# A change to a kernel

A Trainium2 kernel in raw Bass. Each change is traced through the code before it is run; then its result is given, and at the end why.

## The inputs

From the reference program:

~~~python
kernel_name = 'mk_seq_preln_d1_jaxref_r8_f6f91c'
~~~

The reference program's inputs, by name, type and shape:

~~~text
L0_attn_x: float32 [16, 256, 128]
L0_attn_Wd_q_w: float32 [128, 64]
L0_attn_Wd_q_b: float32 [64]
L0_attn_Wu_q_w: float32 [64, 128]
L0_attn_Wu_q_b: float32 [128]
L0_attn_Wq_r_w: float32 [64, 128]
L0_attn_Wq_r_b: float32 [128]
L0_attn_Wk_r_w: float32 [128, 128]
L0_attn_Wk_r_b: float32 [128]
L0_attn_Wd_kv_w: float32 [128, 64]
L0_attn_Wd_kv_b: float32 [64]
L0_attn_Wu_k_w: float32 [64, 128]
L0_attn_Wu_k_b: float32 [128]
L0_attn_Wu_v_w: float32 [64, 128]
L0_attn_Wu_v_b: float32 [128]
L0_attn_Wo_w: float32 [128, 128]
L0_attn_Wo_b: float32 [128]
L0_ffn_gate_w: float32 [128, 24]
L0_ffn_gate_b: float32 [24]
L0_ffn_w1: float32 [24, 128, 512]
L0_ffn_b1: float32 [24, 512]
L0_ffn_w2: float32 [24, 512, 128]
L0_ffn_b2: float32 [24, 128]
~~~

## The kernel

This version passes the check below. Parts that the changes do not touch are left out, as marked.

~~~python
from contextlib import ExitStack
import numpy as np
import concourse.bass as bass
from concourse import mybir
F32 = mybir.dt.float32
BF16 = mybir.dt.bfloat16
U32 = mybir.dt.uint32
I32 = mybir.dt.int32
ALU = mybir.AluOpType
ACT = mybir.ActivationFunctionType
AX = mybir.AxisListType
P = 128
NB, S, D = 16, 256, 128
H, HD = 16, 8
DQ = 64
NE, DF, TOPK = 24, 512, 2
FC = DF // P
QT = S // P
T = NB * S
NT = T // P
NG = 4
NQ = H // NG
NP = 3
VW = 32
KR = NP * NP * HD
SCALE = float(H + 2 * DQ) ** -0.5
EPS = 1e-5
REG = T + P
ROWW = D + 4
TILES = (TOPK * T + NE * (P - 1)) // P
# ... lines 31 to 38 stand in the diff
C_EXP = C_SIN + 2 * S
# ... lines 40 to 46 stand in the diff
W_O = W_KR + 2 * P
# ... lines 48 to 57 left out
def shape_constants():
# ... lines 59 to 70 left out
    for i in range(2):
        c[:, C_COS + i * S:C_COS + (i + 1) * S] = cos
        c[:, C_SIN + i * S:C_SIN + (i + 1) * S] = sin
    c[:, C_EXP:C_EXP + NE] = np.arange(NE)
# ... lines 75 to 80 stand in the diff
    return (TOPK * (P * t + p) + k).astype(np.uint32).reshape(P, NT * TOPK)
def build(nc, x_in, w_in, r_in, b2_in, w1_in, w2_in, c_in, rows_in, out):
    with ExitStack() as ctx:
        def sb(name, shape, dt=F32):
            return ctx.enter_context(nc.sbuf_tensor(name, shape, dt))
        def ps(name, shape):
            return ctx.enter_context(nc.psum_tensor(name, shape, F32))
        def sem(name):
# ... lines 89 to 94 stand in the diff
        consts = sb("consts", [P, NCONST])
# ... lines 96 to 98 left out
        w2 = sb("w2", [P, NE, FC, D])
        rows = sb("rows", [P, NT, TOPK], U32)
        top_all = sb("top_all", [P, NT, TOPK])
        tri16 = sb("tri16", [P, P], BF16)
# ... lines 103 to 109 stand in the diff
        rstd1 = sb("rstd1", [P, NT])
        shift1 = sb("shift1", [P, NT])
# ... lines 112 to 121 stand in the diff
        vm = [sb(f"vm{i}", [P, QT, H, VW]) for i in range(2)]
        mx = [sb(f"mx{i}", [P, QT, NG]) for i in range(2)]
        mrest = sb("mrest", [P, QT, NG])
# ... lines 125 to 130 stand in the diff
            "p (i z h s) -> p i z h s", i=2, z=2, h=H)
# ... lines 132 to 134 left out
        mv2 = sb("mv2", [P, QT, 2])
# ... lines 136 to 142 stand in the diff
        arg8 = sb("arg8", [P, QT, 8], U32)
        argf = sb("argf", [P, QT, TOPK])
        oh = sb("oh", [P, QT * TOPK, NE])
        chosen = sb("chosen", [P, QT, NE], BF16)
        rk = [sb(f"rk{i}", [P, QT + 1, NE]) for i in range(2)]
        ohrk = sb("ohrk", [P, QT * TOPK, NE])
        posf = sb("posf", [P, QT * TOPK])
        pos = sb("pos", [P, QT * TOPK], U32)
        count = sb("count", [P, 3, NE])
        counti = sb("counti", [P, NE], I32)
# ... lines 153 to 160 stand in the diff
        tin = [sb(f"tin{i}", [P, ROWW]) for i in range(SLOTS)]
        ridx = [sb(f"ridx{i}", [P, 1], U32) for i in range(SLOTS)]
# ... lines 163 to 170 left out
        pa = ps("pa", [P, 512])
        pm = ps("pm", [P, 512])
        pb = ps("pb", [P, 512])
# ... lines 174 to 181 left out
        ident = consts[:, C_ID:C_ID + P]
        mturn = pm[0:NP * NG, 0:S]
        IN_USE = 2 * H * S // DF
        SPREAD = 16 * (NP + 1)
        HALF = H // 2
        ld_x0, ld_id, ld_c, ld_w, ld_x, ld_r, ld_w1, ld_b2, ld_w2 = (sem(n) for n in (
            "ld_x0", "ld_id", "ld_c", "ld_w", "ld_x", "ld_r", "ld_w1", "ld_b2", "ld_w2"))
        set_v, set_p, bias_st = sem("set_v"), sem("set_p"), sem("bias_st")
        id_done = sem("id_done")
# ... lines 191 to 196 stand in the diff
        max_in = [sem(f"max_in{j}") for j in range(NQ)]
        part1_done, rest_done, part2_done, part3_done = sem("part1_done"), sem("rest_done"), sem("part2_done"), sem("part3_done")
        stored_parts, neg_st = sem("stored_parts"), sem("neg_st")
        spread_in = [sem(f"spread_in{i}") for i in range(2)]
        s2_full, exp_done, pv_full, norm_st = sem("s2_full"), sem("exp_done"), sem("pv_full"), sem("norm_st")
        ln1_st, rstd1_st, xn_done, xb_done = sem("ln1_st"), sem("rstd1_st"), sem("xn_done"), sem("xb_done")
        xT_full, xT_done, ct_full, ct_done = sem("xT_full"), sem("xT_done"), sem("ct_full"), sem("ct_done")
        r1_full, r1_done, r2_full, r2_done = sem("r1_full"), sem("r1_done"), sem("r2_full"), sem("r2_done")
        turn_st, qk_full, qk_done = sem("turn_st"), sem("qk_full"), sem("qk_done")
        v_full, vst_done, v_done = sem("v_full"), sem("vst_done"), sem("v_done")
        wo_full, x2_done, ln2_st, rstd2_st, xn2_done = sem("wo_full"), sem("x2_done"), sem("ln2_st"), sem("rstd2_st"), sem("xn2_done")
        shift1_st = sem("shift1_st")
# ... lines 209 to 215 stand in the diff
        tT_full, tT_done, ridx_done, w1_done = sem("tT_full"), sem("tT_done"), sem("ridx_done"), sem("w1_done")
        h_full, gelu_done, y_full, y_done = sem("h_full"), sem("gelu_done"), sem("y_full"), sem("y_done")
        back = [sem(f"back{i}") for i in range(NT // CHUNK)]
        weighed, summed, stored = sem("weighed"), sem("summed"), sem("stored")
        final = [sem(f"final{i}") for i in range(2)]
        def wait(eng, s, value):
            if isinstance(value, int) and value <= 0:
                return
            eng.wait_ge(s, value)
        def known_count(eng, value):
            return value if isinstance(value, int) else eng.compute_val(value)
        def wait_apart(eng, s, value):
            if isinstance(value, int):
                wait(eng, s, value)
                return
            value = known_count(eng, value)
# ... lines 232 to 243 stand in the diff
            for k in range(UNROLL):
                step(0, k)
# ... lines 246 to 259 left out
        def expert_of(eng, tile):
            return eng.value_load(table[0:1, 0, bass.ds(tile.n, 1)], min_val=0, max_val=NE - 1)
        class Held:
# ... lines 263 to 269 stand in the diff
            return (b, s, q + 2) if q < 2 else (b + 1, 1 - s, q - 2)
        def leads(held, q):
# ... lines 272 to 285 stand in the diff
            xv = x_in.rearrange("p (t d) -> p t d", t=NT)
            sp.dma_start(x_all[:, 0:2 * QT, :], xv[:, 0:2 * QT, :]).then_inc(ld_x0, 16)
            sp.dma_start(consts[:, 0:C_COS], c_in[:, 0:C_COS]).then_inc(ld_id, 16)
# ... lines 289 to 317 left out
            def add_maxima(m, s, j):
                turned = known_count(sp, m * NQ + (j + 1))
                wait(sp, mt_done, turned)
                sp.dma_start(qrows[s][KR:KR + NP, NG * j:NG * j + NG, :], mrow[j % 2][:, :]).then_inc(max_in[j], 16)
            def store_weighed(b):
# ... lines 323 to 351 stand in the diff
                if known and b < 2:
# ... lines 353 to 355 left out
                if known and NB - 4 <= b < NB:
# ... lines 357 to 370 stand in the diff
                spread_rows(0, 0, half)
            store_parts(1)
            add_maxima(0, 0, 0)
            spread_rows(1, 1, 0)
# ... lines 375 to 390 stand in the diff
                    return
                first = sp.value_load(table[0:1, 1, bass.ds(t.n, 1)], min_val=0, max_val=NE * REG)
                wait(sp, ridx_done, t.n - (SLOTS - 1))
                sp.dma_start(tin[t.slot][:, :], dispatched[bass.ds(first, P), :]).then_inc(tile_in[t.slot], 16)
# ... lines 395 to 407 left out
        def _(pe):
# ... lines 409 to 445 left out
            def x_turned(b):
                wait(pe, xn_done, b + 1)
                wait(pe, vst_done, b)
                for t in range(QT):
                    mm = nc.tensor.transpose(pb[:, t * P:(t + 1) * P], xn[:, t, :], ident)
                mm.then_inc(xT_full, 1)
# ... lines 452 to 462 left out
            def values(b):
                for t in range(QT):
                    mm = nc.tensor.matmul(pb[:, t * P:(t + 1) * P], ct[:, t * P:(t + 1) * P],
                                          wts[:, W_U + 4 * P:W_U + 5 * P], start=True, stop=True)
# ... lines 467 to 481 stand in the diff
                for t in range(QT):
                    mm = nc.tensor.matmul(pa[:, t * NE:(t + 1) * NE], xn2T[:, t * P:(t + 1) * P],
                                          wts[:, W_G:W_G + NE], start=True, stop=True)
# ... lines 485 to 490 stand in the diff
                nc.tensor.matmul(pa[:, NE:w], one16[:, :], chosen[:, 0, :], start=False, stop=False, skip_group_check=True)
                nc.tensor.matmul(pa[:, w:w + NE], one16[:, :], chosen[:, 0, :], start=False, stop=False, skip_group_check=True)
                nc.tensor.matmul(pa[:, w:w + NE], one16[:, :], chosen[:, 1, :], start=False, stop=True,
                                 skip_group_check=True).then_inc(rank_full, 1)
            def step(b, s):
                held = Held(b)
                for h in range(H):
# ... lines 498 to 501 left out
                    if held.attend:
# ... lines 503 to 541 stand in the diff
                x_turned(m)
                compress(m)
                pe.wait_ge(ct_done, m + 1)
                wait(pe, r1_done, m)
# ... lines 546 to 555 left out
            compress(2)
# ... lines 557 to 563 stand in the diff
            for j in range(2):
# ... lines 565 to 571 left out
            for i in range(2):
                mm = nc.tensor.transpose(pa[0:1, i * P:(i + 1) * P], place_[:, i:i + 1], ident)
# ... lines 574 to 605 left out
        def _(act):
# ... lines 607 to 626 left out
            def take_xT(b):
                wait(act, xT_full, b + 1)
                nc.scalar.copy(xnT[:, :], pb[:, 0:S]).then_inc(xT_done, 1)
            def take_ct(b):
                wait(act, ct_full, b + 1)
                nc.scalar.activation(ct[:, :], pb[:, 0:S], ACT.Identity, bias=wts[:, W_B:W_B + 1]).then_inc(ct_done, 1)
            def take_weighted(b):
                wait(act, pv_full, (b + 1) * H)
                wait(act, weighed_st, b * 16)
                nc.scalar.copy(weighed_sb[:, :, :], pv[:, :, :]).then_inc(pv_done, 1)
            def take_values(b):
# ... lines 638 to 659 stand in the diff
            def step(b, s):
                held = Held(b)
                for h in range(H):
                    q, g = divmod(h, NG)
                    if g == 3 and turns(held, q):
                        m, _, j = turning(b, s, q)
# ... lines 666 to 691 stand in the diff
            for m in range(2):
# ... lines 693 to 698 left out
            take_ct(2)
# ... lines 700 to 706 stand in the diff
            nc.scalar.activation(warm[:, :], gtmp[:, 1, 0:1], ACT.Gelu)
            act.wait_ge(table_done, 1)
            def tile_step(turn, k):
# ... lines 710 to 714 left out
                for c in range(FC):
                    last = nc.scalar.activation(hT[t.pair][:, c, :], hps[t.pair][:, :, :].rearrange("p a s -> p (a s)")[:, c * P:(c + 1) * P],
# ... lines 717 to 728 left out
        def _(dve):
# ... lines 730 to 749 left out
            def take_rotary(b, full, turn, col, done, free, bank):
# ... lines 751 to 754 left out
                nc.vector.tensor_tensor(turn[:, :], bank[:, :], consts[:, col:col + 2 * S], ALU.mult).then_inc(done, 1)
            def take_qk(b, bank):
                wait(dve, qk_full, b + 1)
# ... lines 758 to 772 stand in the diff
                wait(dve, xb_done, b + 1)
                xs = x_all[:, bass.ds(b * QT, QT), :]
                nc.vector.tensor_tensor(xs, pa[:, 0:S].rearrange("p (t d) -> p t d", t=QT), xs, ALU.add).then_inc(x2_done, 1)
            def row_stats(b):
                wait_apart(dve, x2_done, b + 1)
                for t in range(QT):
                    nc.vector.bn_stats(st2[:, t, :], x_all[:, bass.ds(b * QT + t, 1), :].rearrange("p o d -> p (o d)")).then_inc(ln2_st, 1)
            def row_means(b):
                wait_apart(dve, ln2_st, b * 2 * QT + QT)
                for t in range(QT):
                    nc.vector.bn_aggr(mv2[:, t, :], st2[:, t, :]).then_inc(ln2_st, 1)
# ... lines 784 to 788 left out
            def best_scores(b):
                wait_apart(dve, sc_done, b + 1)
                for t in range(QT):
                    nc.vector.max(top8[:, t, :], sc[:, t, :]).then_inc(top_st, 1)
            def best_experts(b):
                wait_apart(dve, top_st, b * TOP + 2)
                for t in range(QT):
                    nc.vector.max_index(arg8[:, t, :], top8[:, t, :], sc[:, t, :]).then_inc(top_st, 1)
                nc.vector.tensor_copy(top_all[:, bass.ds(b * QT, QT), :], top8[:, :, 0:TOPK]).then_inc(top_st, 1)
            def expert_numbers(b):
                wait(dve, top_st, b * TOP + 5)
                nc.vector.tensor_copy(argf[:, :, :], arg8[:, :, 0:TOPK]).then_inc(top_st, 1)
            def mark(b):
                wait(dve, top_st, b * TOP + 6)
                nc.vector.tensor_tensor(oh[:, :, :], argf[:, :, :].rearrange("p t k -> p (t k)")[:, :, None].broadcast_to([P, QT * TOPK, NE]),
                                        consts[:, None, C_EXP:C_EXP + NE].broadcast_to([P, QT * TOPK, NE]), ALU.is_equal).then_inc(top_st, 1)
            def mark_tokens(b):
                wait(dve, top_st, (b + 1) * TOP)
                wait(dve, rank_full, b)
                ov = oh[:, :, :].rearrange("p (t k) e -> p t k e", k=TOPK)
                nc.vector.tensor_tensor(chosen[:, :, :], ov[:, :, 0, :], ov[:, :, 1, :], ALU.add).then_inc(chosen_done, 1)
            POS = 3
            def next_rows(b, s):
                wait(dve, rank_full, b + 1)
                wait(dve, rank_done, b + 1)
                nc.vector.tensor_tensor(rk[s][:, :, :], pa[:, 0:(QT + 1) * NE].rearrange("p (t e) -> p t e", e=NE),
                                        rk[1 - s][:, QT:QT + 1, :].broadcast_to([P, QT + 1, NE]), ALU.add).then_inc(rank_done, 1)
            def choose_rows(b, s):
                wait(dve, rank_done, b + 2)
                nc.vector.tensor_tensor(ohrk[:, :, :].rearrange("p (t k) e -> p t k e", k=TOPK),
                                        oh[:, :, :].rearrange("p (t k) e -> p t k e", k=TOPK),
                                        rk[s][:, 0:QT, None, :].broadcast_to([P, QT, TOPK, NE]), ALU.mult).then_inc(pos_st, 1)
            def sum_rows(b):
                wait(dve, pos_st, b * POS + 1)
                nc.vector.tensor_reduce(posf[:, :], ohrk[:, :, :], AX.X, ALU.add).then_inc(pos_st, 1)
# ... lines 824 to 912 stand in the diff
            nc.vector.memset(own_columns(0, 0, 1), 1.0).then_inc(set_v, 1)
            normalise_x(0)
            nc.vector.memset(vm[1][:, :, :, :], 0.0).then_inc(set_v, 1)
            dve.wait_ge(ld_c, 16)
# ... lines 917 to 923 stand in the diff
                c = W_B + 1 + 3 * i
                nc.vector.tensor_scalar(biasqk[:, i, :], consts[:, C_COS:C_COS + S], wts[:, c + 1:c + 2], wts[:, c:c + 1],
                                        ALU.mult, ALU.add).then_inc(bias_st, 1)
# ... lines 927 to 945 left out
            nc.vector.tensor_tensor(brow[:, R_O:R_O + D], pb[:, 0:D], brow[:, R_O:R_O + D], ALU.add).then_inc(obias_st, 1)
# ... lines 947 to 950 left out
# ... lines 951 to 956 stand in the diff
            link(nc.vector.tensor_copy(count[:, 1, :], counti[:, :]))
# ... lines 958 to 1018 left out
        def _(pool):
# ... lines 1020 to 1054 left out
            def add_out_bias(b):
                wait_apart(pool, xn_done, b + 1)
                xs = x_all[:, bass.ds(b * QT, QT), :]
                nc.gpsimd.tensor_tensor(xs, xs, brow[:, None, R_O:R_O + D].broadcast_to([P, QT, D]), ALU.add).then_inc(xb_done, 1)
# ... lines 1059 to 1066 left out
            def third_part(b):
                wait(pool, part2_done, b + 1)
                nc.gpsimd.tensor_tensor(qkp[:, :, 2, :], rest[:, :].rearrange("p (z s) -> p z s", z=2),
                                        qkp[:, :, 1, :], ALU.subtract).then_inc(part3_done, 1)
            def give_values(b, s):
                wait_apart(pool, vst_done, b + 1)
# ... lines 1073 to 1093 stand in the diff
                    deviation_x(10 * QT, NT, 6)
                if held.attend:
                    split_maxima(*turning(b, s, 0)[::2])
                if held.project:
# ... lines 1098 to 1121 stand in the diff
            nc.gpsimd.memset(powers[:, 1, :], EPS).then_inc(set_p, 1)
# ... lines 1123 to 1126 left out
            deviation_x(0, 2 * QT, 0)
# ... lines 1128 to 1134 stand in the diff
                add_biases(m)
# ... lines 1136 to 1147 left out
            for j in range(2):
# ... lines 1149 to 1154 stand in the diff
                    return
# ... lines 1156 to 1186 left out
    w2 = a["ffn_w2"].reshape(NE, FC, P, D).transpose(2, 0, 1, 3).reshape(P, NE * FC * D)
# ... lines 1188 to 1197 left out
~~~

## The check

Each version is built for the chip and then run in the instruction-level simulator with its race detector on. The run must end, and the outputs must be finite and agree with the reference within bounds. A version can fail by a data race, a semaphore race, a deadlock, NaN or inf, wrong values, a read of memory that it has not written, or a refusal by the build. The simulator fills memory that was never written with NaN and refuses most reads of bytes that still belong to an earlier tile. The race detector takes semaphore waits and drains, with what follows from them, as order. Queue order serves between TensorE's matmuls and transposes, except in the row-tile case below; on another engine it does not order a compute instruction's write after an earlier compute instruction's read, whatever the distance. It also counts as data races, when nothing orders them, two engines on one PSUM bank and 32-partition quadrant, reads included; two matmuls from different row tiles of one tiling mode into one bank and quadrant; and two Pool instructions in which different Q7 cores both read or both write the same 16 partitions, the cores being counted from each operand's start partition. A wait on an engine's compute instruction covers its earlier compute instructions. Most reads of SBUF or PSUM bytes last written under another tensor's name are refused, padding included.

## Change 1, to the kernel above

~~~diff
--- before.py
+++ after.py
@@ -31,8 +31,8 @@
 UNROLL, SLOTS = 8, 8
 TILES = -(-TILES // UNROLL) * UNROLL
 CHUNK = 4
-PADR = 1 + QT
-PLAN = 13
+PADR = 16
+PADDED, PLAN = 4, 17
 C_ID, C_TRI, C_ONE = 0, P, 2 * P
 C_COS = 3 * P
 C_SIN = C_COS + 2 * S
@@ -40,7 +40,9 @@
 C_BASE = C_EXP + NE
 C_PART = C_BASE + NE
 C_PAD = C_PART + 1
-NCONST = C_PAD + 1
+C_OWN = C_PAD + 1
+C_STEP = C_OWN + 2 * NE
+NCONST = C_STEP + 2
 W_D = 0
 W_U = W_D + P
 W_KR = W_U + 5 * P
@@ -75,6 +77,11 @@
     c[:, C_BASE:C_BASE + NE] = np.arange(NE) * REG
     c[:, C_PART] = p
     c[:, C_PAD] = TOPK * T
+    for i in range(2):
+        n = i * P + p
+        own, left = n * PADR // P, n - NE * P // PADR
+        c[:, C_OWN + i * NE:C_OWN + (i + 1) * NE] = ROWW * (own[:, None] == np.arange(NE))
+        c[:, C_STEP + i] = ROWW * np.where(left < 0, n * PADR % P, NE * REG + PADR * left)
     return c
 def result_rows():
     p, t, k = np.ogrid[0:P, 0:NT, 0:TOPK]
@@ -89,6 +96,7 @@
             return ctx.enter_context(nc.semaphore(name))
         dispatched = nc.dram_tensor("dispatched", ((NE + 1) * REG, ROWW), F32, kind="Internal").ap()
         weighed_out = nc.dram_tensor("weighed_out", (2, P, S), F32, kind="Internal").ap()
+        inverse_out = nc.dram_tensor("inverse_out", (H, S), F32, kind="Internal").ap()
         parts_out = nc.dram_tensor("parts_out", (2, NP, D * S), BF16, kind="Internal").ap()
         results = nc.dram_tensor("results", (TOPK * T, D), F32, kind="Internal").ap()
         x_all = sb("x_all", [P, NT, D])
@@ -103,7 +111,9 @@
         one16 = sb("one16", [P, P], BF16)
         ident16 = sb("ident16", [P, P], BF16)
         powers = sb("powers", [P, 3, NT])
-        biasqk = sb("biasqk", [P, 2, S])
+        work = sb("work", [P, 10 * S])
+        turn1, turn2, qk, rest, biasqk = (work[:, 2 * S * i:2 * S * (i + 1)] for i in range(5))
+        biasqk = biasqk.rearrange("p (i s) -> p i s", i=2)
         st1 = sb("st1", [P, NT, 6])
         mv1 = sb("mv1", [P, NT, 2])
         ve1 = sb("ve1", [P, NT])
@@ -112,10 +122,6 @@
         xn = sb("xn", [P, QT, D])
         xnT = sb("xnT", [P, S])
         ct = sb("ct", [P, S])
-        turn1 = sb("turn1", [P, 2 * S])
-        turn2 = sb("turn2", [P, 2 * S])
-        qk = sb("qk", [P, 2 * S])
-        rest = sb("rest", [P, 2 * S])
         weighed_sb = sb("weighed_sb", [P, 2, S])
         qkp = sb("qkp", [P, 2, NP, S], BF16)
         vst = sb("vst", [P, QT, D])
@@ -125,6 +131,7 @@
         mxp = [sb(f"mxp{i}", [P, QT, NP, NG], BF16) for i in range(2)]
         mrow = [sb(f"mrow{i}", [NP * NG, S], BF16) for i in range(2)]
         pr = [sb(f"pr{i}", [P, NG, QT, S]) for i in range(2)]
+        few = sb("few", [P, H * S // P])
         sums = sb("sums", [P, S])
         outT = sb("outT", [P, S])
         spread = w2[:, :, :, :].rearrange("p e c d -> p (e c d)")[:, 0:2 * H * S].bitcast(BF16).rearrange(
@@ -136,7 +143,7 @@
         ve2 = sb("ve2", [P, QT])
         rstd2 = sb("rstd2", [P, QT])
         shift2 = sb("shift2", [P, QT])
-        pay = sb("pay", [P, QT, TOPK, ROWW])
+        pay = [sb(f"pay{i}", [P, QT, TOPK, ROWW]) for i in range(2)]
         xn2T = sb("xn2T", [P, S])
         sc = sb("sc", [P, QT, NE])
         top8 = sb("top8", [P, QT, 8])
@@ -153,8 +160,10 @@
         past = sb("past", [P, 2, NE])
         place_ = sb("place_", [P, 4])
         table = sb("table", [1, 2, P], I32)
-        ends = sb("ends", [1, NE], I32)
-        padt = qkp[:, :, :, :].rearrange("p z i s -> p (z i s)")[:, 0:2 * PADR * ROWW].bitcast(F32).rearrange("p (k w) -> p k w", k=PADR)
+        own_ends = sb("own_ends", [P, 2, NE])
+        firsts = sb("firsts", [P, 2, 2])
+        pad_rows = sb("pad_rows", [P, 2], U32)
+        padt = work[:, 0:PADR * ROWW].rearrange("p (k w) -> p k w", k=PADR)
         warm = sb("warm", [P, 1])
         gates = sb("gates", [P, NT, TOPK])
         gtmp = sb("gtmp", [P, 2, NT])
@@ -191,6 +200,7 @@
         pad_st = sem("pad_st")
         s1_full, max_done, split_st, split_done = sem("s1_full"), sem("max_done"), sem("split_st"), sem("split_done")
         weighed_st, nums_in, sums_in, shift_st = sem("weighed_st"), sem("nums_in"), sem("sums_in"), sem("shift_st")
+        few_in, inv_out = sem("few_in"), sem("inv_out")
         obias_full, obias_st = sem("obias_full"), sem("obias_st")
         mt_full, mt_done = sem("mt_full"), sem("mt_done")
         inv_st, pv_done = sem("inv_st"), sem("pv_done")
@@ -209,7 +219,7 @@
         x2T_full, x2T_done, gate_full, sc_done = sem("x2T_full"), sem("x2T_done"), sem("gate_full"), sem("sc_done")
         top_st, chosen_done, rank_full, rank_done = sem("top_st"), sem("chosen_done"), sem("rank_full"), sem("rank_done")
         pos_st, idx_done, sent = sem("pos_st"), sem("idx_done"), sem("sent")
-        plan_st, table_full, table_done, pads_out, ends_done = sem("plan_st"), sem("table_full"), sem("table_done"), sem("pads_out"), sem("ends_done")
+        plan_st, table_full, table_done, pads_out = sem("plan_st"), sem("table_full"), sem("table_done"), sem("pads_out")
         gate_st, gexp_done = sem("gate_st"), sem("gexp_done")
         tile_in = [sem(f"tile_in{i}") for i in range(SLOTS)]
         tile_out = [sem(f"tile_out{i}") for i in range(SLOTS)]
@@ -232,12 +242,12 @@
             eng.wait_ge(ld_c, 16)
             eng.wait_ge(s, value)
         def pipeline(eng, step):
-            step(0, 0)
-            step(1, 1)
-            with eng.Fori(0, (NB - 6) // 2) as i:
+            for b in range(4):
+                step(b, b % 2)
+            with eng.Fori(0, (NB - 8) // 2) as i:
                 for odd in range(2):
-                    step(i * 2 + (2 + odd), odd)
-            for b in range(NB - 4, NB + 2):
+                    step(i * 2 + (4 + odd), odd)
+            for b in range(NB - 4, NB + 4):
                 step(b, b % 2)
         def tile_pipeline(eng, step):
             turns = TILES // UNROLL
@@ -263,7 +273,7 @@
             def __init__(self, b):
                 known = isinstance(b, int)
                 self.attend, self.lead, self.project, self.prepare = (not known or b + i < NB for i in range(4))
-                self.route, self.send = (not known or 0 <= b - i < NB for i in (1, 2))
+                self.weigh, self.mix, self.route, self.send = (not known or 0 <= b - i < NB for i in (1, 2, 3, 4))
         def leading(b, s, q):
             return (b, s, q + 3) if q < 1 else (b + 1, 1 - s, q - 1)
         def turning(b, s, q):
@@ -272,14 +282,6 @@
             return held.attend if q < 1 else held.lead
         def turns(held, q):
             return held.attend if q < 2 else held.lead
-        SP_PADS = NE // 2
-        def pad(eng, first, last):
-            eng.wait_ge(ends_done, 1)
-            with eng.Fori(0, (last - first) // 4) as i:
-                for k in range(4):
-                    end = eng.value_load(ends[0:1, bass.ds(i * 4 + (first + k), 1)], min_val=0, max_val=NE * REG - PADR * P)
-                    eng.dma_start(dispatched[bass.ds(end, PADR * P), :].rearrange("(p k) w -> p k w", p=P),
-                                  padt).then_inc(pads_out, 16)
         block = ctx.enter_context(nc.Block())
         @block.sync
         def _(sp):
@@ -323,29 +325,39 @@
                 done, read = known_count(sp, b + 1), known_count(sp, b * 16)
                 wait(sp, pv_done, done)
                 wait(sp, nums_in, read)
+                wait(sp, few_in, read)
+                sp.dma_start(weighed_out.rearrange("r p s -> p r s"), weighed_sb[:, :, :]).then_inc(weighed_st, 16)
+            def weighed_rows():
+                return weighed_out.rearrange("r (c i x) s -> (r c i) (x s)", c=NG, i=2)
+            def load_few(b):
+                stores, stored_inv = known_count(sp, (b + 1) * 16), known_count(sp, b * 16)
+                wait(sp, weighed_st, stores)
+                wait(sp, inv_out, stored_inv)
+                sp.dma_start(few[:, :], weighed_rows()[:, 0:S].rearrange("n (k w) -> n k w", k=HD)).then_inc(few_in, 16)
+            def store_inverse(b):
+                done, read = known_count(sp, b + 1), known_count(sp, b * 16)
+                wait(sp, inv_st, done)
                 wait(sp, sums_in, read)
-                sp.dma_start(weighed_out.rearrange("r p s -> p r s"), weighed_sb[:, :, :]).then_inc(weighed_st, 16)
+                sp.dma_start(inverse_out.rearrange("n (k w) -> n k w", k=HD), few[:, :]).then_inc(inv_out, 16)
             def load_weighed(b):
                 stores, used = known_count(sp, (b + 1) * 16), known_count(sp, b)
                 wait(sp, weighed_st, stores)
+                wait(sp, wo_full, used)
+                sp.dma_start(outT[:, :], weighed_rows()[:, S:(HD + 1) * S]).then_inc(nums_in, 16)
+                wait(sp, inv_out, stores)
                 wait(sp, norm_st, used)
-                rows_out = weighed_out.rearrange("r (c i x) s -> (r c i) (x s)", c=NG, i=2)
-                sp.dma_start(sums[:, :], rows_out[:, None, 0:S].broadcast_to([H, HD, S])).then_inc(sums_in, 16)
-                wait(sp, wo_full, used)
-                sp.dma_start(outT[:, :], rows_out[:, S:(HD + 1) * S]).then_inc(nums_in, 16)
+                sp.dma_start(sums[:, :], inverse_out[:, None, :].broadcast_to([H, HD, S])).then_inc(sums_in, 16)
             def step(b, s):
                 held = Held(b)
                 known = isinstance(b, int)
                 if held.lead and not (known and b == 0):
                     spread_rows(b + 1, 1 - s, 1)
-                if held.route:
+                if held.weigh:
                     store_weighed(b - 1)
                 if held.attend:
                     add_maxima(*turning(b, s, 0))
-                if held.route:
-                    load_weighed(b - 1)
-                if held.attend:
-                    add_maxima(*turning(b, s, 1))
+                if held.weigh:
+                    load_few(b - 1)
                 if held.project and not (known and b < 2):
                     e = (b - 2) * (NE // (NB - 4))
                     sp.dma_start(w1[:, bass.ds(e, NE // (NB - 4)), 0:DF], w1v[:, bass.ds(e, NE // (NB - 4)), :]).then_inc(ld_w1, 16)
@@ -357,14 +369,26 @@
                     n = (NE - IN_USE) // 4
                     e = IN_USE + n * (b - (NB - 4))
                     sp.dma_start(w2[:, e:e + n, :, :], w2v[:, e:e + n, :, :]).then_inc(ld_w2, 16)
+                if held.attend:
+                    add_maxima(*turning(b, s, 1))
+                if held.weigh:
+                    store_inverse(b - 1)
                 if held.project:
                     store_parts(b + 2)
                 if held.lead:
                     add_maxima(*turning(b, s, 2))
+                if held.weigh:
+                    load_weighed(b - 1)
+                if known and b == NB:
+                    second_weights(0, IN_USE)
                 if held.project:
                     spread_rows(b + 2, s, 0)
                 if held.lead:
                     add_maxima(*turning(b, s, 3))
+            def second_weights(first, last):
+                sp.wait_ge(s2_full, NB * H)
+                for e in range(first, last, 4):
+                    sp.dma_start(w2[:, e:e + 4, :, :], w2v[:, e:e + 4, :, :]).then_inc(ld_w2, 16)
             sp.wait_ge(neg_st, 2)
             store_parts(0)
             for half in range(2):
@@ -375,16 +399,9 @@
             add_maxima(0, 0, 1)
             spread_rows(1, 1, 1)
             pipeline(sp, step)
-            def second_weights(first, last):
-                for e in range(first, last, 4):
-                    sp.dma_start(w2[:, e:e + 4, :, :], w2v[:, e:e + 4, :, :]).then_inc(ld_w2, 16)
-            sp.wait_ge(s2_full, NB * H)
-            second_weights(0, IN_USE // 2)
-            pad(sp, 0, SP_PADS)
-            sp.dma_start(dispatched[NE * REG:NE * REG + P, :], padt[:, 0, :]).then_inc(pads_out, 16)
-            second_weights(IN_USE // 2, IN_USE)
             sp.wait_ge(table_done, 1)
             sp.wait_ge(sent, QT * TOPK * 16 * NB)
+            sp.wait_ge(pads_out, 32)
             def step(turn, k):
                 t = Tile(turn, k, 0)
                 if not t.real:
@@ -467,15 +484,16 @@
                 mm.then_inc(v_full, 1)
             def project_out(b):
                 wait(pe, norm_st, b + 1)
-                wait(pe, rank_done, b + 1)
+                wait(pe, sc_done, b)
                 for t in range(QT):
                     mm = nc.tensor.matmul(pa[:, t * P:(t + 1) * P], outT[:, t * P:(t + 1) * P],
                                           wts[:, W_O:W_O + P], start=True, stop=True)
                 mm.then_inc(wo_full, 1)
             def x2_turned(b, s):
                 wait(pe, xn2_done, b + 1)
+                wait(pe, rank_done, b + 1)
                 for t in range(QT):
-                    mm = nc.tensor.transpose(pa[:, t * P:(t + 1) * P], pay[:, t, 0, 0:D], ident)
+                    mm = nc.tensor.transpose(pa[:, t * P:(t + 1) * P], pay[s][:, t, 0, 0:D], ident)
                 mm.then_inc(x2T_full, 1)
             def gate(b):
                 wait(pe, x2T_done, b + 1)
@@ -485,6 +503,7 @@
                 mm.then_inc(gate_full, 1)
             def rank(b):
                 wait(pe, chosen_done, b + 1)
+                wait(pe, x2_done, min(b + 2, NB) if isinstance(b, int) else b + 2)
                 w = QT * NE
                 nc.tensor.matmul(pa[:, 0:w], tri16[:, :], chosen[:, :, :].rearrange("p t e -> p (t e)"),
                                  start=True, stop=False, skip_group_check=True)
@@ -503,39 +522,38 @@
                         pass2(b, s, h)
                     if g == 2 and turns(held, q):
                         turn_max(*turning(b, s, q))
-                    if held.send and (q, g) == (1, 1):
-                        rank(b - 2)
-                    if held.prepare and (q, g) == (2, 1):
-                        x_turned(b + 3)
-                    if q == 0 and g == 1 and held.route:
+                    if h == 1 and held.weigh:
                         for t in range(QT):
                             weigh(b - 1, 1 - s, NQ - 1, t)
                     if q > 0 and g % 2 == 1 and held.attend:
                         weigh(b, s, q - 1, g // 2)
                     if held.project:
-                        if (q, g) == (0, 0):
+                        if h == 0:
                             wait(pe, r1_done, b + 3)
                             rotary(b + 2, 1, r2_full, pb)
-                        elif (q, g) == (0, 3):
+                        elif h == 3:
                             wait(pe, r2_done, b + 3)
                             plain(b + 2, pb)
-                        elif (q, g) == (1, 1):
+                        elif h == 6:
                             wait(pe, qk_done, b + 3)
                             values(b + 2)
                     if held.prepare:
-                        if (q, g) == (2, 2):
+                        if h == 8:
+                            x_turned(b + 3)
+                        elif h == 10:
                             compress(b + 3)
-                        elif (q, g) == (3, 1):
+                        elif h == 13:
                             wait(pe, ct_done, b + 4)
                             rotary(b + 3, 0, r1_full, pb)
-                    if held.send:
-                        if (q, g) == (0, 0):
+                    if held.mix:
+                        if h == 4:
+                            project_out(b - 2)
+                        elif h == 12:
+                            x2_turned(b - 2, s)
+                        elif h == 14:
                             gate(b - 2)
-                    if held.route:
-                        if (q, g) == (2, 2):
-                            project_out(b - 1)
-                        elif (q, g) == (3, 3):
-                            x2_turned(b - 1, 1 - s)
+                    if held.route and h == 8:
+                        rank(b - 3)
             pe.wait_ge(ld_id, 16)
             pe.wait_ge(ld_w, 32)
             for m in range(2):
@@ -557,7 +575,7 @@
             pe.wait_ge(ct_done, 3)
             pe.wait_ge(r1_done, 2)
             rotary(2, 0, r1_full, pb)
-            pe.wait_ge(set_v, 7)
+            pe.wait_ge(set_v, 8)
             pe.wait_ge(id_done, 1)
             for h in range(NG):
                 pass1(0, 0, h)
@@ -638,22 +656,23 @@
                 wait(act, v_full, b + 1)
                 wait(act, v_done, b)
                 nc.scalar.copy(vst[:, :, :], pb[:, 0:S].rearrange("p (t d) -> p t d", t=QT)).then_inc(vst_done, 1)
-            def normalise_x(b):
+            def normalise_x(b, t):
                 if isinstance(b, int) and b < 5:
                     act.wait_ge(shift1_st, 6)
                 wait_apart(act, xT_full, b)
-                for t in range(QT):
-                    last = nc.scalar.activation(xn[:, t, :], x_all[:, bass.ds(b * QT + t, 1), :].rearrange("p o d -> p (o d)"),
-                                                ACT.Identity, bias=shift1[:, bass.ds(b * QT + t, 1)],
-                                                scale=rstd1[:, bass.ds(b * QT + t, 1)])
-                last.then_inc(xn_done, 1)
-            def normalise_rows(b):
-                wait_apart(act, sent, b * (QT * TOPK * 16))
+                last = nc.scalar.activation(xn[:, t, :], x_all[:, bass.ds(b * QT + t, 1), :].rearrange("p o d -> p (o d)"),
+                                            ACT.Identity, bias=shift1[:, bass.ds(b * QT + t, 1)],
+                                            scale=rstd1[:, bass.ds(b * QT + t, 1)])
+                if t == QT - 1:
+                    last.then_inc(xn_done, 1)
+            def normalise_rows(b, s, t):
+                if t == 0:
+                    wait_apart(act, sent, (b - 1) * (QT * TOPK * 16))
                 wait_apart(act, shift_st, (b + 1) * 2)
-                for t in range(QT):
-                    last = nc.scalar.activation(pay[:, t, :, 0:D], x_all[:, bass.ds(b * QT + t, 1), :].broadcast_to([P, TOPK, D]),
-                                                ACT.Identity, bias=shift2[:, t:t + 1], scale=rstd2[:, t:t + 1])
-                last.then_inc(xn2_done, 1)
+                last = nc.scalar.activation(pay[s][:, t, :, 0:D], x_all[:, bass.ds(b * QT + t, 1), :].broadcast_to([P, TOPK, D]),
+                                            ACT.Identity, bias=shift2[:, t:t + 1], scale=rstd2[:, t:t + 1])
+                if t == QT - 1:
+                    last.then_inc(xn2_done, 1)
             def take_x2T(b):
                 wait(act, x2T_full, b + 1)
                 nc.scalar.copy(xn2T[:, :], pa[:, 0:S]).then_inc(x2T_done, 1)
@@ -666,26 +685,27 @@
                         take_maxima(m, j)
                     if held.attend:
                         exponents(b, h)
-                    if held.route and (q, g) == (3, 2):
-                        normalise_rows(b - 1)
-                    if held.route and (q, g) == (3, 3) and not (isinstance(b, int) and b == NB):
-                        take_x2T(b - 1)
+                    if held.prepare:
+                        if h < QT:
+                            normalise_x(b + 3, h)
+                        elif h == 9:
+                            take_xT(b + 3)
+                        elif h == 11:
+                            take_ct(b + 3)
                     if held.project:
-                        if (q, g) == (1, 0):
+                        if h == 5:
                             first_part(b + 2)
-                        elif (q, g) == (1, 3):
+                        elif h == 7:
                             take_values(b + 2)
+                        elif h == 8:
                             second_part(b + 2)
-                    if held.prepare:
-                        if (q, g) == (0, 0):
-                            normalise_x(b + 3)
-                        elif (q, g) == (2, 1):
-                            take_xT(b + 3)
-                        elif (q, g) == (2, 3):
-                            take_ct(b + 3)
-                    if held.route:
-                        if (q, g) == (0, 2):
-                            take_weighted(b - 1)
+                    if held.weigh and h == 2:
+                        take_weighted(b - 1)
+                    if held.mix:
+                        if 9 <= h < 9 + QT:
+                            normalise_rows(b - 2, s, h - 9)
+                        elif h == 13:
+                            take_x2T(b - 2)
             act.wait_ge(ld_id, 16)
             nc.scalar.copy(ident16[:, :], ident).then_inc(id_done, 1)
             act.wait_ge(ld_w, 32)
@@ -700,7 +720,6 @@
             take_maxima(0, 0)
             take_maxima(0, 1)
             pipeline(act, step)
-            pad(act, SP_PADS, NE)
             act.wait_ge(gate_st, 1)
             nc.scalar.activation(gtmp[:, 1, :], gtmp[:, 0, :], ACT.Exp).then_inc(gexp_done, 1)
             act.wait_ge(gexp_done, 1)
@@ -758,15 +777,12 @@
                 wait(dve, turn_st, (b + 1) * 2)
                 wait(dve, rest_done, b)
                 nc.vector.tensor_tensor(qk[:, :], bank[:, :], turn1[:, :], ALU.add).then_inc(qk_done, 1)
-            INV = 4
-            def invert_sums(b, t):
-                if t == 0:
-                    wait(dve, sums_in, (b + 1) * 16)
-                some = sums[:, t * S // INV:(t + 1) * S // INV]
-                nc.vector.reciprocal(some, some).then_inc(inv_st, 1)
+            def invert_sums(b):
+                wait(dve, few_in, (b + 1) * 16)
+                nc.vector.reciprocal(few[:, :], few[:, :]).then_inc(inv_st, 1)
             def normalise_out(b):
                 wait(dve, nums_in, (b + 1) * 16)
-                wait(dve, inv_st, (b + 1) * INV)
+                wait(dve, sums_in, (b + 1) * 16)
                 nc.vector.tensor_tensor(outT[:, :], outT[:, :], sums[:, :], ALU.mult).then_inc(norm_st, 1)
             def take_out(b):
                 wait(dve, wo_full, b + 1)
@@ -824,89 +840,62 @@
             def place(b):
                 wait(dve, pos_st, b * POS + 2)
                 nc.vector.tensor_copy(pos[:, :], posf[:, :]).then_inc(pos_st, 1)
-            def make_padding():
-                dve.wait_ge(stored_parts, NB * 16)
-                nc.vector.memset(padt, 0.0).then_inc(pad_st, 1)
-                dve.wait_ge(pad_st, 1)
-                nc.vector.tensor_copy(padt[:, :, D].bitcast(U32),
-                                      consts[:, C_PAD:C_PAD + 1].broadcast_to([P, PADR])).then_inc(pad_st, 1)
-            def mark_ends(s):
-                dve.wait_ge(pad_st, 2)
-                dve.wait_ge(rank_done, NB)
-                nc.vector.tensor_copy(ends[:, :], rk[s][0:1, QT, :]).then_inc(ends_done, 1)
             def step(b, s):
                 held = Held(b)
                 for h in range(H):
                     q, g = divmod(h, NG)
-                    straight = isinstance(b, int) and b >= NB
                     if isinstance(b, int) and b == 0 and q < 2 and g == 0:
                         stats_x((10 + 3 * q) * QT, (13 + 3 * q) * QT)
-                    if held.project and (q, g) == (1, 0):
-                        take_qk(b + 2, pb)
-                    if held.route and (q, g) == (3, 0):
-                        row_means(b - 1)
                     if leads(held, q):
                         m, ms, j = leading(b, s, q)
                         maximum(m, ms, j, g)
-                    if held.send:
-                        if (q, g) == (0, 0):
+                    if held.project:
+                        if h == 1:
+                            take_rotary(b + 2, r2_full, turn2, C_SIN, r2_done, False, pb)
+                        elif h == 4:
+                            take_qk(b + 2, pb)
+                    if held.prepare and h == 14:
+                        take_rotary(b + 3, r1_full, turn1, C_COS, r1_done, True, pb)
+                    if held.weigh and h == 10:
+                        invert_sums(b - 1)
+                    if held.mix:
+                        if h == 3:
+                            normalise_out(b - 2)
+                        elif h == 5:
+                            take_out(b - 2)
+                        elif h == 6:
+                            row_stats(b - 2)
+                        elif h == 7:
+                            row_means(b - 2)
+                        elif h == 15:
                             gate_scores(b - 2)
-                        elif (q, g) == (0, 1):
-                            best_scores(b - 2)
-                        elif (q, g) == (0, 2):
-                            best_experts(b - 2)
-                        elif (q, g) == (0, 3):
-                            expert_numbers(b - 2)
-                        elif (q, g) == (1, 1):
-                            next_rows(b - 2, s)
-                            if straight:
-                                if b == NB:
-                                    mark_ends(s)
-                                choose_rows(b - 2, s)
-                                sum_rows(b - 2)
-                                place(b - 2)
-                        elif (q, g) == (1, 2) and not straight:
-                            sum_rows(b - 2)
-                    if held.project:
-                        if (q, g) == (0, 1):
-                            take_rotary(b + 2, r2_full, turn2, C_SIN, r2_done, False, pb)
-                    if held.prepare and (q, g) == (3, 2):
-                        take_rotary(b + 3, r1_full, turn1, C_COS, r1_done, True, pb)
                     if held.route:
-                        if (q, g) == (2, 0):
-                            invert_sums(b - 1, 0)
-                            invert_sums(b - 1, 1)
-                        elif (q, g) == (2, 1):
-                            invert_sums(b - 1, 2)
-                            invert_sums(b - 1, 3)
-                        elif (q, g) == (2, 3):
-                            take_out(b - 1)
-                    if held.send:
-                        if (q, g) == (0, 3):
-                            mark(b - 2)
-                        elif (q, g) == (1, 1) and not straight:
-                            choose_rows(b - 2, s)
-                        elif (q, g) == (1, 2) and not straight:
-                            place(b - 2)
-                    if isinstance(b, int) and b == NB - 1 and (q, g) == (2, 0):
-                        make_padding()
-                    if held.send and (q, g) == (0, 3):
-                        mark_tokens(b - 2)
-                    if held.route:
-                        if (q, g) == (2, 1):
-                            normalise_out(b - 1)
-                        elif (q, g) == (2, 3):
-                            row_stats(b - 1)
-                        elif (q, g) == (3, 3) and isinstance(b, int) and b == NB:
-                            dve.wait_ge(x2T_full, NB)
-                            nc.vector.tensor_copy(xn2T[:, :], pa[:, 0:S]).then_inc(x2T_done, 1)
+                        if h == 0:
+                            best_scores(b - 3)
+                        elif h == 2:
+                            best_experts(b - 3)
+                        elif h == 3:
+                            expert_numbers(b - 3)
+                        elif h == 5:
+                            mark(b - 3)
+                        elif h == 6:
+                            mark_tokens(b - 3)
+                        elif h == 9:
+                            next_rows(b - 3, 1 - s)
+                        elif h == 10:
+                            choose_rows(b - 3, 1 - s)
+                        elif h == 11:
+                            sum_rows(b - 3)
+                        elif h == 12:
+                            place(b - 3)
             links = [0]
             def link(ins):
                 links[0] += 1
                 ins.then_inc(plan_st, 1)
                 dve.wait_ge(plan_st, links[0])
             nc.vector.memset(vm[0][:, :, :, :], 0.0).then_inc(set_v, 1)
-            nc.vector.memset(pay[:, :, :, D:ROWW], 0.0).then_inc(set_v, 1)
+            nc.vector.memset(pay[0][:, :, :, D:ROWW], 0.0).then_inc(set_v, 1)
+            nc.vector.memset(pay[1][:, :, :, D:ROWW], 0.0).then_inc(set_v, 1)
             dve.wait_ge(ld_x0, 16)
             stats_x(0, 2 * QT)
             dve.wait_ge(set_v, 1)
@@ -917,7 +906,7 @@
             nc.vector.tensor_copy(tri16[:, :], consts[:, C_TRI:C_TRI + P]).then_inc(set_v, 1)
             nc.vector.tensor_copy(one16[:, :], consts[:, C_ONE:C_ONE + P]).then_inc(set_v, 1)
             nc.vector.tensor_copy(rk[1][:, QT, :], consts[:, C_BASE:C_BASE + NE]).then_inc(rank_done, 1)
-            dve.wait_ge(set_v, 4)
+            dve.wait_ge(set_v, 5)
             nc.vector.memset(own_columns(1, 0, 1), 1.0).then_inc(set_v, 1)
             dve.wait_ge(ld_w, 32)
             for i in range(2):
@@ -951,6 +940,11 @@
             pipeline(dve, step)
             after = rk[(NB - 1) % 2][:, QT, :]
             dve.wait_ge(rank_done, NB + 1)
+            link(nc.vector.tensor_tensor(own_ends[:, :, :], after[:, None, :].broadcast_to([P, 2, NE]),
+                                         consts[:, C_OWN:C_OWN + 2 * NE].rearrange("p (i e) -> p i e", i=2), ALU.mult))
+            link(nc.vector.tensor_reduce(firsts[:, 0, :], own_ends[:, :, :], AX.X, ALU.add))
+            link(nc.vector.tensor_tensor(firsts[:, 1, :], firsts[:, 0, :], consts[:, C_STEP:C_STEP + 2], ALU.add))
+            link(nc.vector.tensor_copy(pad_rows[:, :], firsts[:, 1, :]))
             link(nc.vector.tensor_tensor(count[:, 0, :], after, consts[:, C_BASE:C_BASE + NE], ALU.subtract))
             link(nc.vector.tensor_scalar(counti[:, :], count[:, 0, :], float(P - 1), None, ALU.add))
             link(nc.vector.tensor_scalar(counti[:, :], counti[:, :], 7, None, ALU.arith_shift_right))
@@ -1073,21 +1067,34 @@
                 wait_apart(pool, pv_full, (b - 1) * H)
                 nc.gpsimd.tensor_copy(own_columns(s, 1, HD),
                                       vst[:, :, :].rearrange("p t (n i d) -> p (t n) i d", n=H // 2, i=2)).then_inc(v_done, 1)
-            def send(b, s):
-                wait_apart(pool, sent, b * (QT * TOPK * 16))
-                nc.gpsimd.tensor_copy(pay[:, :, :, D].bitcast(U32),
-                                      rows[:, bass.ds(b * QT, QT), :]).then_inc(idx_done, 1)
-                wait(pool, idx_done, b + 1)
-                if isinstance(b, int) and b == NB - 1:
-                    pool.wait_ge(pads_out, 16 * (NE + 1))
-                wait_apart(pool, pos_st, (b + 1) * 3)
-                wait_apart(pool, xn2_done, b + 1)
-                for t in range(QT):
-                    for k in range(TOPK):
-                        n = t * TOPK + k
-                        nc.gpsimd.indirect_dma_start(
-                            dispatched, bass.IndirectOffsetOnAxis(ap=pos[:, n:n + 1], axis=0),
-                            pay[:, t, k, :], None).then_inc(sent, 16)
+            def send(b, s, t):
+                if t == 0:
+                    wait_apart(pool, sent, (b - 1) * (QT * TOPK * 16))
+                    nc.gpsimd.tensor_copy(pay[s][:, :, :, D].bitcast(U32),
+                                          rows[:, bass.ds(b * QT, QT), :]).then_inc(idx_done, 1)
+                    wait(pool, idx_done, b + 1)
+                    wait_apart(pool, pos_st, (b + 1) * 3)
+                    wait_apart(pool, xn2_done, b + 1)
+                for k in range(TOPK):
+                    n = t * TOPK + k
+                    nc.gpsimd.indirect_dma_start(
+                        dispatched, bass.IndirectOffsetOnAxis(ap=pos[:, n:n + 1], axis=0),
+                        pay[s][:, t, k, :], None).then_inc(sent, 16)
+            def send_padding():
+                pool.wait_ge(plan_st, PADDED)
+                pool.wait_ge(pad_st, 2)
+                windows = dispatched.rearrange("r (w o) -> (r w) o", o=1)
+                for i in range(2):
+                    nc.gpsimd.indirect_dma_start(
+                        windows, bass.IndirectOffsetOnAxis(ap=pad_rows[:, i:i + 1], axis=0),
+                        padt.rearrange("p k w -> p (k w)"), None).then_inc(pads_out, 16)
+            def make_padding():
+                pool.wait_ge(part2_done, NB)
+                pool.wait_ge(part3_done, NB)
+                nc.gpsimd.memset(padt, 0.0).then_inc(pad_st, 1)
+                pool.wait_ge(pad_st, 1)
+                nc.gpsimd.tensor_copy(padt[:, :, D].bitcast(U32),
+                                      consts[:, C_PAD:C_PAD + 1].broadcast_to([P, PADR])).then_inc(pad_st, 1)
             def step(b, s):
                 held = Held(b)
                 if isinstance(b, int) and b == 1:
@@ -1098,24 +1105,27 @@
                     sum_turns(b + 2)
                 if held.lead:
                     give_values(b + 1, 1 - s)
+                if held.send:
+                    send(b - 4, s, 1)
                 if held.attend:
                     split_maxima(*turning(b, s, 1)[::2])
                 if held.project:
                     leave(b + 2)
+                    add_out_bias(b + 2)
                 if held.lead:
                     split_maxima(*turning(b, s, 2)[::2])
+                if held.mix:
+                    deviation_rows(b - 2)
                 if held.project:
                     third_part(b + 2)
-                if held.send:
-                    send(b - 2, s)
-                if held.project:
-                    add_out_bias(b + 2)
                 if held.lead:
                     split_maxima(*turning(b, s, 3)[::2])
                 if held.route:
-                    deviation_rows(b - 1)
+                    send(b - 3, 1 - s, 0)
                 if held.prepare:
                     add_biases(b + 3)
+                if isinstance(b, int) and b == NB - 1:
+                    make_padding()
             def minus_one(i):
                 nc.gpsimd.memset(spread[64:96, i, 1, :, :].rearrange("p h s -> p (h s)"), -1.0).then_inc(neg_st, 1)
             nc.gpsimd.memset(powers[:, 0, :], -0.5).then_inc(set_p, 1)
@@ -1128,7 +1138,7 @@
             pool.wait_ge(shift1_st, 2)
             minus_one(1)
             pool.wait_ge(neg_st, 2)
-            pool.wait_ge(set_v, 7)
+            pool.wait_ge(set_v, 8)
             pool.wait_ge(ld_r, 16)
             pool.wait_ge(bias_st, 4)
             for m in range(2):
@@ -1149,6 +1159,7 @@
                 split_maxima(0, j)
             pool.wait_ge(ld_x, 32)
             pipeline(pool, step)
+            send_padding()
             def tile_step(turn, k):
                 t = Tile(turn, k, -1)
                 if not t.real:
~~~

### Trace

1. Hunks in order.
- Constants: `PADR` 16, `PLAN` 17, `PADDED` 4, new const columns `C_OWN`, `C_STEP`.
- DRAM `inverse_out`. `turn1`, `turn2`, `qk`, `rest`, `biasqk` become views of `work`; `few` is new; `pay` doubles; `own_ends`, `firsts`, `pad_rows` are new; `padt` moves to `work`.
- Semaphores `few_in`, `inv_out` are added and `ends_done` goes.
- `pipeline` has four static leading steps, a loop and eight static trailing steps. `Held` gains `weigh`, `mix`, and `route`/`send` shift to lags 3 and 4.
- SP: the reciprocal goes through `few` and `inverse_out`; `second_weights` moves to step NB.
- PE: `project_out`, `x2_turned`, `gate`, `rank` are rescheduled on bank `pa`.
- ACT: both normalisations are split by `t`.
- DVE: schedule, `set_v` thresholds, four new links.
- Pool: `send` is split in two across steps; padding goes by indirect DMA.

2. Loop bounds. Static b is 0..3, the loop has (16-8)/2 = 4 trips giving 4..11, then 12..19. Send half 1 uses b-4, reaching 15 at b=19. Second-half parity: `send(b - 4, s, 1)` has batch parity s, and `send(b - 3, 1 - s, 0)` has parity 1-s. Both match `normalise_rows(b - 2, s, ...)`. w1 chunks run at b=2..13, 12 chunks of 2 experts = 24. Closed.

3. Padding indices. With n=0..255, own = n//8 and the split point is 24*128//16 = 192. For n<192 the start is 132*(end+16*(n%8)), eight windows of 16 rows covering exactly 128 rows from the end. For n≥192 it is 132*(24*4224+16*(n-192)), at most 1024 rows into the last region of 4224. A region end is at most 4096 rows in, so 128 more still fit. The largest value is below 25*4224*132 = 13,939,200, under 2^24, so fp32 is exact. Windows do not meet sent rows. `own_ends` and its followers are separate links; `pad_rows` is link 4 if no link precedes the pipeline, and `PLAN` 13+4 = 17 agrees with four added links. The left-out lines before the pipeline cannot be checked.

4. Does `padt` overwrite live data? It spans 16*132 = 2112 columns of `work`: the four 512-column views and 64 columns of `biasqk`. The last project is at b=13 and the last prepare at b=12. `make_padding` at b=15 waits `part2_done` ≥16 and `part3_done` ≥16. The first covers ACT's reads and, through `qk_done`, DVE's `turn1` read; the second covers Pool's earlier reads. Memset then copy is ordered by `pad_st`. All bytes carry the name `work`. Closed.

5. Bank `pa`. In step b: `project_out(b-2)` waits `sc_done` b-2, which is the score copy of batch b-3. `rank(b-3)` waits `x2_done` b-1, so `take_out(b-2)` has read. `x2_turned(b-2)` waits `rank_done` b-1; the initial 1 plus batches 0..b-3 gives b-1. At b=18, `rank(15)` waits min(17,16)=16. Closed. `next_rows(b-3,1-s)` puts batch 15 in `rk[1]`, the tensor `after` names.

6. The reciprocal. `store_weighed` waits `few_in` and `nums_in` of the prior batch; `load_few` waits `inv_out`; `store_inverse` waits `inv_st` and `sums_in`; `load_weighed` waits `inv_out`, `norm_st`, `wo_full`. `few` is 128 by 32 = 16*8*32 elements. Each of these semaphores has one DMA outstanding. In step b, `wo_full` ≥ b-1 comes from `project_out(b-2)` at h=4. No cycle appears.

7. `sent`. One batch is four DMAs, 64 counts. Before, `send(b)` waited `sent` ≥ 64b, so no batch was issued until all earlier ones had landed, and every waited total equalled everything issued. Now:
`wait_apart(pool, sent, (b - 1) * (QT * TOPK * 16))`, only at t=0.
At step 16 Pool issues `send(12, 0, 1)`, whose increments carry the total from 800 to 832. Later in that step comes `send(13, 1, 0)`, which waits `sent` ≥ 12*64 = 768, then `idx_done` ≥14, `pos_st` ≥42 and `xn2_done` ≥14. It issues two more DMAs, up to 864. None of these waits is on batch 12's second half.

8. Who waits at 832? ACT at step 16, h=9: `normalise_rows(14, 0, 0)` waits `sent` ≥ 13*64 = 832, before overwriting `pay[0]`, which `send(12, 0, 1)` reads. Are batch 13's increments kept behind this wait? In the middle of the run, attention work may couple the engines: ACT's `exponents`, PE's `pass2` and the maxima. At step 16 `held.attend` is false, so none of it runs. `place(13)` at DVE h=12 needs `rank(13)` from PE h=8, which needs `x2_done` 15 from DVE h=5. None needs ACT's h=9. `xn2_done` 14 was raised in step 15. So batch 13's first two DMAs may be in flight before ACT's wait is satisfied.

9. Can they fill the count wrongly? Each DMA posts 16 separate increments as its engines finish. The Trainium skill's DMA page states that two DMAs in flight on one semaphore let later early completions satisfy a wait meant for an earlier one, and that DMAs through the same queue are not ordered in completion. For example, one of batch 12's shares outstanding plus one of batch 13's arrived still gives 832. ACT would then write `pay[0]` while that share is being read.

10. The Pool wait has the same shape: at step 17 `send(14, 0, 0)` waits 832 when 896 counts have been issued. Another stream keeps its buffers apart: each `tile_in[slot]` is its own semaphore, while `sent` no longer has the full-drain wait that made one semaphore enough.

11. Remaining places. `windows` has row width one while the data is 2112 wide; the printed lines do not settle how the builder treats that. `pads_out` is waited at its full 32. `second_weights` waits `s2_full` 256 before replacing `spread`. The `set_v` thresholds rise by one for the added `pay[1]` memset. Pool's `pad_rows` read follows `plan_st` 4.

12. Weighing. The data reuse intended is right by count, but the count on `sent` can be met by increments of a different batch. The overwrite of `pay` is the consequence of the same missing order, so the ambiguous wait is met first. The builder's view of `windows` is a smaller risk. The forecast is a semaphore race on `sent`.

Verdict before the run: it fails with a semaphore race (chance of passing: 27 in 100).

### Result

The version failed with a data race.

~~~text
RaceCondition: Single-core race (core 0)
WRITE(pos) without proper synchronization with prior op READ(pos) that updates sent to 16, but this WRITE only waited on sent >= 0.
Prior Instruction I-8496 :  PL DMACopy out=[dt.float32@dispatched_set:[[132, 105600], [1, 132]]] in=[dt.float32@pay0_set:[[528, 128], [1, 132]], dt.uint32@pos_set:[[4, 128], [1, 1]], R[Pool_last_index_8494]] queue=qPoolDynamic mode=Copy oob_is_err=True cce_op=AluOpType.bypass single_packet=False ant_dge_precooked=False  update:S[sent]+=16
Current Instruction I-6901 : DVE TensorCopy wait:S[pos_st]>=R[DVE_tmp_6898] out=[dt.uint32@pos_set:[[4, 128], [1, 4]]] in=[dt.float32@posf_set:[[4, 128], [1, 4]]]  update:S[pos_st]++1
~~~

## Trying a fix

The message's writer is DVE's `place` in the loop; the reader is `pay0`'s first `sent` DMA, batch 0 of `send`. At step 4, `place(1)` rewrites the single `pos`. It waits only on `pos_st`, and its chain through `sc_done` and `xn2_done` leads to `normalise_rows(1)`, which the change relaxed to `sent` >= (1 - 1) * 64 = 0, the message's number. The old wait, b * 64, had protected `pos` too; the change doubled only `pay`. A repair can drain every earlier batch before `pos` is rewritten: `sent` >= 64b in `place(b)`. Two `pos` tensors would also end this overlap, but would leave the counts of steps 7 to 10 ambiguous. With the wait, `pos_st` keeps batch b's DMAs behind all earlier increments, which also cures both `(b - 1)` waits.

~~~diff
--- before.py
+++ after.py
@@ -839,4 +839,5 @@
                 nc.vector.tensor_reduce(posf[:, :], ohrk[:, :, :], AX.X, ALU.add).then_inc(pos_st, 1)
             def place(b):
+                wait_apart(dve, sent, b * (QT * TOPK * 16))
                 wait(dve, pos_st, b * POS + 2)
                 nc.vector.tensor_copy(pos[:, :], posf[:, :]).then_inc(pos_st, 1)
~~~

`place(b)` now follows all 64b counts, and batch b's increments follow `place(b)`, so every `sent` wait is unambiguous. No cycle shows: in step b, `send(b - 4, s, 1)` needs nothing from DVE's `place(b - 3)` at h=12, and `send(b - 3, 1 - s, 0)` comes after it. `pay` stays doubled. The main risk is a fault hidden until now, above all the width-one `windows` in `send_padding`; a further register on DVE is a smaller one. Chance of passing: 73 in 100.

The patched version passed the check.

The run confirms that the added wait ends the reported race and that the width-one `windows` builds and passes; the patched version was not run on a chip. The patch cures the fault and keeps `pay` doubled, but two batches can no longer be in flight together. Two `pos` tensors with one `sent` semaphore per parity would keep that overlap. The cure of the `(b - 1)` waits follows from the order, not from a separate run. The cause's link through `sc_done` rests on the left-out `gate_scores`.

## Why change 1 failed

A DMA's index operand is a source like its data. The Trainium skill's DMA page states that only the full completion count means that all of a DMA's data has landed. In the failing code nothing puts `place(1)` after any count of batch 0, so nothing shows that its indices have been read.

A chip could be harmed too (not run). In the tail, `deviation_rows(15)` precedes `send(14, ...)` on Pool, so `place(15)` waits on neither the issue nor the completion of batch 14's DMAs. Rows could go to batch 15's places.

The trace in hindsight. No step visited the tensor `pos`. Step 7 quoted the loosened `(b - 1) * (QT * TOPK * 16)` and step 8 followed it to `pay[0]` alone, as if the doubled tensor were all that the old wait protected. The printed `pos = sb("pos", [P, QT * TOPK], U32)`, the `ap=pos[:, n:n+1]` in `send`, and `place`, whose only wait is on `pos_st`, showed a second tenant.

Step 12 ranked the semaphore race first and was wrong: the detector stopped at batch 0 on `pos`. The ambiguity of steps 7 to 10 does stand in the failing code, since batch 13's increments are ordered neither after ACT's wait for 832 nor after the increments it counts, though no run reports it. The patched version lacks it: `place(13)` waits 832, and `send(13, 1, 0)` waits `pos_st` ≥ 42, so no batch 13 increment exists before batch 12 has landed. The `windows` doubt in steps 11 and 12 did not stop the patched version.

To carry over. When a change doubles one buffer and loosens a completion wait by one turn, list every other tensor that the same DMAs read, index operands included, and find what now orders its next write.
